# A change to a kernel

A Trainium2 kernel in Tile for eight cores. Each change is traced through the code before it is run; then its result is given, and at the end why.

## The inputs

From the reference program:

~~~python
kernel_name = 'mk_adaln_ffn_d1_seqx_r4_f331c0'
_drawn_inputs = setup_float32
def setup_float32(seed: int=0):
    np.random.seed(seed)
    _w = jnp.asarray
    def _rec_inputs():
        import jax
        import jax.numpy as jnp
        _rk = jax.random.key(0)
        x = -7.109e-05 + 0.9999 * jax.random.normal(jax.random.fold_in(_rk, 1), (16, 256, 256), jnp.float32)
        _lenS = 256 - jax.random.randint(jax.random.fold_in(_rk, 7), (16,), 0, max(1, 256 // 4) + 1, jnp.int32)
        _lenS2 = 256 - jax.random.randint(jax.random.fold_in(_rk, 8), (16,), 0, max(1, 256 // 4) + 1, jnp.int32)
        cond_1024 = 0.00386106 + 1.00199 * jax.random.normal(jax.random.fold_in(_rk, 11), (16, 256), jnp.float32)
        return (x, cond_1024)
    x, cond_1024 = _rec_inputs()
    def _L0_cond_setup():
        import jax, jax.numpy as jnp
        import numpy as np
        import math
        IN_F = 256
        OUT_F = 256
        B = 16
        L = 1024
        key = jax.random.key(0)
        k1, k2, k3 = jax.random.split(key, 3)
        Efou = jax.random.normal(k1, (B, L, IN_F), dtype=jnp.float32)
        y = jax.random.normal(k2, (B, IN_F), dtype=jnp.float32)
        weight = jax.random.normal(k3, (1, OUT_F, IN_F, 1), dtype=jnp.float32)
        return {'Efou': Efou, 'y': y, 'weight': weight}
    _L0_cond_all = _L0_cond_setup()
    _L0_cond_in = {k: v for k, v in _L0_cond_all.items() if k in ('weight',)}
    del _L0_cond_all
    def _L0_ffn_setup():
        import jax, jax.numpy as jnp
        import numpy as np
        NUM_EXPERTS = 8
        TOP_K = 2
        key = jax.random.key(0)
        ks = jax.random.split(key, 6)
        B, S, D, F = (2, 512, 256, 1024)
        E = NUM_EXPERTS
        sd = 1.0 / np.sqrt(D)
        sf = 1.0 / np.sqrt(F)
        return {'x': jax.random.normal(ks[0], (B, S, D), dtype=jnp.float32), 'gate_w': jax.random.normal(ks[1], (E, D), dtype=jnp.float32) * sd, 'w1': jax.random.uniform(ks[2], (F, E, D), dtype=jnp.float32, minval=-sd, maxval=sd), 'b1': jax.random.uniform(ks[3], (E, F), dtype=jnp.float32, minval=-sd, maxval=sd), 'w2': jax.random.uniform(ks[4], (D, E, F), dtype=jnp.float32, minval=-sf, maxval=sf), 'b2': jax.random.uniform(ks[5], (E, D), dtype=jnp.float32, minval=-sf, maxval=sf)}
    _L0_ffn_all = _L0_ffn_setup()
    _L0_ffn_in = {k: v for k, v in _L0_ffn_all.items() if k in ('gate_w', 'w1', 'b1', 'w2', 'b2')}
    del _L0_ffn_all
    return {'x': x, 'cond_1024': cond_1024, 'L0_cond_weight': _L0_cond_in['weight'], 'L0_ffn_gate_w': _L0_ffn_in['gate_w'], 'L0_ffn_w1': _L0_ffn_in['w1'], 'L0_ffn_b1': _L0_ffn_in['b1'], 'L0_ffn_w2': _L0_ffn_in['w2'], 'L0_ffn_b2': _L0_ffn_in['b2']}
def setup_float32(seed=0):
    import zlib
    import numpy as np
    out = dict(_drawn_inputs(seed))
    spreads = {}
    factors = {'L0_ffn_b1': 8.0, 'L0_ffn_b2': 6.725}
    for name, (base, spread) in spreads.items():
        noise = np.random.default_rng([zlib.crc32(name.encode()), seed]).standard_normal(out[name].shape)
        drawn = base * np.exp(spread * noise) if base else spread * noise
        out[name] = jnp.asarray(drawn.astype(out[name].dtype))
    for name, factor in factors.items():
        out[name] = (out[name] * factor).astype(out[name].dtype)
    return out
def setup_inputs():
    return {k: jnp.asarray(v).astype(jnp.bfloat16) for k, v in setup_float32(0).items()}
~~~

## The kernel

This version passes the check below.

~~~python
import concourse.bass as bass
from concourse import libnrt, mybir
BF = mybir.dt.bfloat16
F32 = mybir.dt.float32
ALU = mybir.AluOpType
AF = mybir.ActivationFunctionType
AX = mybir.AxisListType
GROUPS = [list(range(8))]
ALL = ("core_a", "core_b", "hbm")
WIN = ((0, 64), (0, 112), (32, 144), (48, 144))
BASE = 144
XS = 64
CHUNKS = ((0, 32), (32, 80), (80, 128), (128, 144))
KT = 16
WARM = 5
def input_shard_spec():
    return {
        "x": (ALL, None, None),
        "cond_1024": (ALL, None),
    }
def route_to_rank0(arm):
    base = arm.logical - arm.logical % 8
    dst = libnrt.PhysicalAddress.from_phys(libnrt.logical_to_physical_core_id(base, 0))
    def mask(r):
        return libnrt.get_dma_mask_from_physical(libnrt.logical_to_physical_core_id(base + r, 0), dst.phys)
    return dst, mask(arm.logical % 8), sum(mask(r).bit_count() for r in range(8))
def kernel(tc, ins, outs):
    nc = tc.nc
    PE, V, A, G = nc.tensor, nc.vector, nc.scalar, nc.gpsimd
    out = outs[0]
    x_d, y_d, w_d, g_d = ins["x"], ins["cond_1024"], ins["L0_cond_weight"], ins["L0_ffn_gate_w"]
    w1_d, b1_d, w2_d, b2_d = ins["L0_ffn_w1"], ins["L0_ffn_b1"], ins["L0_ffn_w2"], ins["L0_ffn_b2"]
    pid = nc.partition_id()
    nch = len(CHUNKS)
    with (
        tc.sbuf_pool(name="cst", bufs=1) as cst,
        tc.psum_pool(name="pmm", bufs=2) as pmm,
        tc.psum_pool(name="pl2", bufs=2) as pl2,
        tc.psum_pool(name="pac", bufs=2) as pac,
    ):
        def S(shape, dt, name):
            return cst.tile(shape, dt, name=name)
        wnat = S([128, 2, 256], BF, "wnat")
        yg = S([16, 256], BF, "yg")
        b1n = S([8, 128], BF, "b1n")
        x = S([128, 2, 2, 256], BF, "x")
        w1n = S([128, 8, 256], BF, "w1n")
        w2n = S([128, 2, 1024], BF, "w2n")
        b2a = S([8, 256], BF, "b2a")
        ident = S([128, 128], BF, "ident")
        ones = S([128, 512], BF, "ones")
        tri = S([128, 128], BF, "tri")
        iota = S([128, BASE + XS, 8], BF, "iota")
        earlier = S([128, 8, 8], F32, "earlier")
        mhalf = S([128, 4], F32, "mhalf")
        dcol = [S([128, 8, 2, hi - lo], BF, "d%d" % i) for i, (lo, hi) in enumerate(CHUNKS)]
        rcol = [S([128, 8, 2, hi - lo], BF, "r%d" % i) for i, (lo, hi) in enumerate(CHUNKS)]
        dsh = S([128, 8, 2, XS], BF, "dsh")
        rsh = S([128, 8, 2, XS], BF, "rsh")
        ysh = S([XS, 256], BF, "ysh")
        zsh = S([128, XS // KT, 256], BF, "zsh")
        ovf = S([128, 8], F32, "ovf")
        ovfs = S([128, 8, 8], F32, "ovfs")
        ngr = [(hi - lo) // KT for lo, hi in CHUNKS]
        ysb = [S([128, n, 256], BF, "y%d" % i) for i, n in enumerate(ngr)]
        zsb = [S([128, n, 256], BF, "z%d" % i) for i, n in enumerate(ngr)]
        xr = S([128, 4, 256], F32, "xr")
        ob = [S([128, 256], BF, "o%d" % t) for t in range(4)]
        fin = [S([128, 8, 256], BF, "f%d" % t) for t in range(4)]
        shared = [t[:] for t in (*rcol, *zsb, *fin, rsh, zsh, ovfs)]
        with (
            tc.collective(replica_groups=GROUPS, shared_outs=shared, sems=2 * nch + 7) as cc,
            tc.manual_schedule(),
        ):
            sems = list(cc.sems)
            nc.sync.dma_start(out=wnat[:], in_=w_d[:].rearrange("z (t p) i u -> p t (z i u)", p=128))
            nc.scalar.dma_start(out=yg[0:2, :], in_=y_d[:])
            nc.sync.dma_start(out=x[:], in_=x_d[:].rearrange("b (t p) l -> p b t l", p=128))
            nc.scalar.dma_start(out=yg[2:10, :], in_=g_d[:])
            nc.sync.dma_start(out=w1n[:], in_=w1_d[:, bass.ds(pid, 1), :].rearrange("(t p) e d -> p t (e d)", p=128))
            nc.sync.dma_start(out=w2n[:], in_=w2_d[:, bass.ds(pid, 1), :].rearrange("(t p) e f -> p t (e f)", p=128))
            nc.sync.dma_start(out=b1n[:], in_=b1_d[bass.ds(pid, 1), :].rearrange("e (c p) -> (e c) p", p=128))
            nc.sync.dma_start(out=b2a[:], in_=b2_d[:])
            tiny = S([128, 1], F32, "tiny")
            V.memset(tiny[:], 0.0)
            A.activation(tiny[:], tiny[:], AF.Exp)
            V.memset(ident[:], 0.0)
            V.memset(ones[:], 1.0)
            V.memset(mhalf[:], -0.5)
            G.affine_select(out=ident[:], in_=ident[:], compare_op=ALU.not_equal, fill=1.0, base=0, pattern=[[-1, 128]], channel_multiplier=1)
            G.affine_select(out=tri[:], in_=ones[:, 0:128], compare_op=ALU.is_ge, fill=0.0, base=0, pattern=[[1, 128]], channel_multiplier=-1)
            G.iota(iota[:], [[1, BASE + XS], [0, 8]], base=1, channel_multiplier=0, allow_small_or_imprecise_dtypes=True)
            V.memset(earlier[:], 1.0)
            G.affine_select(out=earlier[:], in_=earlier[:], compare_op=ALU.is_gt, fill=0.0, base=0, pattern=[[1, 8], [-1, 8]], channel_multiplier=0)
            pd = pmm.tile([128, 512], F32, tag="mm", name="pd")
            for _ in range(WARM):
                PE.matmul(pd[:], ones[:, 0:128], ones[:], start=True, stop=True)
            pw = pac.tile([128, 2, 256], BF, tag="ac", name="pw")
            pyg = pac.tile([128, 2, 16], BF, tag="ac", name="pyg")
            for ih in range(2):
                for ot in range(2):
                    PE.transpose(pw[:, ih, ot * 128:(ot + 1) * 128], wnat[:, ot, ih * 128:(ih + 1) * 128], ident[:])
            for ih in range(2):
                PE.transpose(pyg[:, ih, 0:10], yg[0:10, ih * 128:(ih + 1) * 128], ident[0:10, 0:10])
            wT = S([128, 2, 256], BF, "wT")
            wsq = S([128, 2, 256], BF, "wsq")
            ygT = S([128, 2, 10], F32, "ygT")
            gTb = S([128, 2, 8], BF, "gTb")
            y2 = S([128, 2, 2], BF, "y2")
            V.tensor_copy(out=wT[:], in_=pw[:])
            A.activation(wsq[:], wT[:], AF.Square)
            V.tensor_copy(out=gTb[:], in_=pyg[:, :, 2:10])
            V.tensor_copy(out=ygT[:], in_=pyg[:, :, 0:10])
            px = [pmm.tile([128, 2, 256], BF, tag="mm", name="px%d" % b) for b in range(2)]
            xT = [S([128, 2, 256], BF, "xT%d" % b) for b in range(2)]
            xy = S([128, 2, 2, 256], BF, "xy")
            for b in range(2):
                for lh in range(2):
                    for ih in range(2):
                        PE.transpose(px[b][:, lh, ih * 128:(ih + 1) * 128], x[:, b, ih, lh * 128:(lh + 1) * 128], ident[:])
            V.tensor_copy(out=xT[0][:], in_=px[0][:])
            A.copy(out=xT[1][:], in_=px[1][:])
            V.tensor_tensor(out=y2[:], in0=ygT[:, :, 0:2], in1=ygT[:, :, 0:2], op=ALU.mult)
            for ih in range(2):
                V.tensor_scalar(out=xy[:, ih, 0, :], in0=x[:, 0, ih, :], scalar1=ygT[:, ih, 0:1], scalar2=None, op0=ALU.mult)
                A.activation(xy[:, ih, 1, :], x[:, 1, ih, :], AF.Copy, scale=ygT[:, ih, 1:2])
            sma = pl2.tile([128, 4, 256], F32, tag="l2", name="sma")
            smb = pl2.tile([128, 4, 256], F32, tag="l2", name="smb")
            pv = sma[:, 0, 0:32].rearrange("p (b i e) -> p b i e", b=2, i=2)
            pl = sma[:, 2, 0:32].rearrange("p (t e) -> p t e", t=4)
            pn = smb[:, 0, 0:4].rearrange("p (o b) -> p o b", o=2)
            pp = smb[:, 2, 0:32].rearrange("p (t e) -> p t e", t=4)
            def gate_part(b):
                for ih in range(2):
                    for lh in range(2):
                        PE.matmul(pv[:, b, ih, :], xT[b][:, lh, ih * 128:(ih + 1) * 128], gTb[:, lh, :], start=(lh == 0), stop=(lh == 1))
            gate_part(0)
            for ot in range(2):
                for ih in range(2):
                    PE.matmul(pn[:, ot, :], wsq[:, ih, ot * 128:(ot + 1) * 128], y2[:, ih, :], start=(ih == 0), stop=(ih == 1))
            gate_part(1)
            nrm = S([128, 4], F32, "nrm")
            dn = S([128, 4], F32, "dn")
            V.tensor_scalar(out=nrm[:].rearrange("p (b o) -> p o b", b=2), in0=pn, scalar1=256e-8, scalar2=None, op0=ALU.add)
            G.tensor_tensor(out=dn[:], in0=nrm[:], in1=mhalf[:], op=ALU.pow)
            vy = S([128, 2, 2, 8], F32, "vy")
            vhi = S([128, 2, 2, 8], BF, "vhi")
            vlo = S([128, 2, 2, 8], BF, "vlo")
            ybc = ygT[:, :, 0:2].rearrange("p i b -> p b i").unsqueeze(3).to_broadcast([128, 2, 2, 8])
            V.tensor_tensor(out=vhi[:], in0=pv, in1=ybc, op=ALU.mult)
            V.tensor_tensor(out=vy[:], in0=pv, in1=ybc, op=ALU.mult)
            V.tensor_tensor(out=vlo[:], in0=vy[:], in1=vhi[:], op=ALU.subtract)
            for t in range(4):
                b, ot = divmod(t, 2)
                for ih in range(2):
                    PE.matmul(pl[:, t, :], wT[:, ih, ot * 128:(ot + 1) * 128], vhi[:, b, ih, :], start=(t == 0 and ih == 0), stop=False, skip_group_check=True)
            for t in range(4):
                b, ot = divmod(t, 2)
                for ih in range(2):
                    PE.matmul(pl[:, t, :], wT[:, ih, ot * 128:(ot + 1) * 128], vlo[:, b, ih, :], start=False, stop=(ih == 1), skip_group_check=True)
            srt = S([128, 4, 8], F32, "srt")
            mask = S([128, 4, 8], BF, "mask")
            posb = S([128, 4, 8], BF, "posb")
            lg = S([128, 4, 8], F32, "lg")
            ex = S([128, 4, 8], F32, "ex")
            for t in range(4):
                V.max(out=srt[:, t, :], in_=pl[:, t, :])
            V.tensor_tensor(out=mask[:], in0=pl, in1=srt[:, :, 1:2].to_broadcast([128, 4, 8]), op=ALU.is_ge)
            h = S([128, 4, 256], BF, "h")
            ph = [pac.tile([128, 2, 256], F32, tag="ac", name="ph%d" % ot) for ot in range(2)]
            for ot in range(2):
                for ih in range(2):
                    PE.matmul(ph[ot][:], wT[:, ih, ot * 128:(ot + 1) * 128], xy[:, ih, :, :], start=(ih == 0), stop=(ih == 1))
            PE.matmul(pp, tri[:], mask[:], start=True, stop=False)
            for u in range(3):
                n = 3 - u
                PE.matmul(pp[:, u + 1:4, :], ones[:, 0:128], mask[:, u, :].unsqueeze(1).to_broadcast([128, n, 8]), start=False, stop=(u == 2))
            pc = smb[:, 3, 0:8]
            for t in range(4):
                PE.matmul(pc, ones[:, 0:128], mask[:, t, :], start=(t == 0), stop=(t == 3), skip_group_check=True)
            def tokens(ot, b):
                A.activation(h[:, 2 * b + ot, :], ph[ot][:, b, :], AF.Copy, scale=dn[:, 2 * b + ot:2 * b + ot + 1])
            tokens(0, 0)
            tokens(1, 0)
            tokens(0, 1)
            tokens(1, 1)
            V.tensor_copy(out=lg[:], in_=pl)
            V.tensor_tensor(out=ex[:], in0=lg[:], in1=srt[:, :, 0:1].to_broadcast([128, 4, 8]), op=ALU.subtract)
            V.tensor_tensor(out=posb[:], in0=pp, in1=mask[:], op=ALU.mult)
            V.tensor_scalar(out=ovf[:], in0=pc, scalar1=float(BASE), scalar2=0.0, op0=ALU.subtract, op1=ALU.max)
            inc = cc.remote_dma_broadcast_einops(ovfs[:], ovf[:], remote_sem=sems[2 * nch + 6], repeat="R p f -> S p R f")
            cc_wait_ovf = inc
            w1T = S([128, 2, 1024], BF, "w1T")
            w2T = S([128, 8, 256], BF, "w2T")
            b1T = S([128, 8], F32, "b1T")
            def w1_transpose(dh):
                p1 = pmm.tile([128, 1024], BF, tag="mm", name="p1")
                for fc in range(8):
                    PE.transpose(p1[:, fc * 128:(fc + 1) * 128], w1n[:, fc, dh * 128:(dh + 1) * 128], ident[:])
                return p1
            def w2_transpose(hf):
                p2 = pac.tile([128, 4, 256], BF, tag="ac", name="p2")
                for fc in range(4):
                    for dh in range(2):
                        PE.transpose(p2[:, fc, dh * 128:(dh + 1) * 128], w2n[:, dh, (4 * hf + fc) * 128:(4 * hf + fc + 1) * 128], ident[:])
                return p2
            def w2_out(hf, p2):
                V.tensor_copy(out=w2T[:, 4 * hf:4 * hf + 4, :], in_=p2[:])
            P = [S([128, hi - lo, 8], BF, "P%d" % t) for t, (lo, hi) in enumerate(WIN)]
            def one_hot(ci, tiles=range(4)):
                lo, hi = CHUNKS[ci]
                for t in tiles:
                    wl, wh = WIN[t]
                    a, b = max(lo, wl), min(hi, wh)
                    if a < b:
                        V.tensor_tensor(out=P[t][:, a - wl:b - wl, :], in0=iota[:, a:b, :], in1=posb[:, t, :].unsqueeze(1).to_broadcast([128, b - a, 8]), op=ALU.is_equal)
            Psh = S([128, XS, 8], BF, "Psh")
            posx = S([128, 8], BF, "posx")
            offp = S([128, 8, 8], F32, "offp")
            off = S([128, 8], F32, "off")
            def one_hot_shared():
                cc.wait_inc(sems[2 * nch + 6], cc_wait_ovf, acquire=[ovfs[:]])
                V.tensor_tensor(out=offp[:], in0=ovfs[:].rearrange("p r e -> p e r"), in1=earlier[:, bass.ds(pid, 1), :].to_broadcast([128, 8, 8]), op=ALU.mult)
                V.tensor_reduce(out=off[:], in_=offp[:], axis=AX.X, op=ALU.add)
                V.tensor_tensor(out=off[:], in0=off[:], in1=posb[:, 3, :], op=ALU.add)
                V.scalar_tensor_tensor(out=posx[:], in0=posb[:, 3, :], scalar=BASE + 0.5, in1=off[:], op0=ALU.is_gt, op1=ALU.mult)
                V.tensor_tensor(out=Psh[:], in0=iota[:, BASE:BASE + XS, :], in1=posx[:].unsqueeze(1).to_broadcast([128, XS, 8]), op=ALU.is_equal)
            def gather_shared(dh):
                pg = pac.tile([128, 64, 8], F32, tag="ac", name="pg")
                PE.matmul(pg[:, 0:XS, :], h[:, 3, dh * 128:(dh + 1) * 128], Psh[:], start=True, stop=True)
                V.tensor_copy(out=dsh[:, :, dh, :], in_=pg[:, 0:XS, :].rearrange("p c e -> p e c"))
            rs = [S([128, n, 2, XS], BF, "rs%d" % n) for n in (4, 2, 1)]
            def dispatch_shared():
                inc = cc.remote_dma_broadcast_einops(
                    rsh[:].rearrange("p r a b -> p r (a b)"), dsh[:].rearrange("p r a b -> p r (a b)"),
                    remote_sem=sems[2 * nch + 4], rearrange="R p S f -> S p R f")
                cc.wait_inc(sems[2 * nch + 4], inc, acquire=[rsh[:]])
            def sum_shared():
                V.tensor_tensor(out=rs[0][:], in0=rsh[:, 0:4], in1=rsh[:, 4:8], op=ALU.add)
                V.tensor_tensor(out=rs[1][:], in0=rs[0][:, 0:2], in1=rs[0][:, 2:4], op=ALU.add)
                V.tensor_tensor(out=rs[2][:], in0=rs[1][:, 0:1], in1=rs[1][:, 1:2], op=ALU.add)
            pgt = {}
            def gather(ci, dh, pool, tag):
                lo, hi = CHUNKS[ci]
                n = hi - lo
                order = sorted((t for t, (wl, wh) in enumerate(WIN) if max(lo, wl) < min(hi, wh)), key=lambda t: (max(lo, WIN[t][0]) - min(hi, WIN[t][1]), t))
                assert WIN[order[0]][0] <= lo and WIN[order[0]][1] >= hi
                pg = pool.tile([128, 64, 8] if tag == "ac" else [128, 128, 8], F32, tag=tag, name="pg")
                pgt[ci, dh] = pg
                for k, t in enumerate(order):
                    wl, wh = WIN[t]
                    a, b = max(lo, wl), min(hi, wh)
                    PE.matmul(pg[:, a - lo:b - lo, :], h[:, t, dh * 128:(dh + 1) * 128], P[t][:, a - wl:b - wl, :], start=(k == 0), stop=(k == len(order) - 1))
            def gather_out(ci, dh, eng):
                n = CHUNKS[ci][1] - CHUNKS[ci][0]
                (A.copy if eng else V.tensor_copy)(out=dcol[ci][:, :, dh, :], in_=pgt[ci, dh][:, 0:n, :].rearrange("p c e -> p e c"))
            def dispatch(ci):
                inc = cc.remote_dma_broadcast_einops(
                    rcol[ci][:].rearrange("p r a b -> p r (a b)"), dcol[ci][:].rearrange("p r a b -> p r (a b)"),
                    remote_sem=sems[ci], rearrange="R p S f -> S p R f")
                cc.wait_inc(sems[ci], inc, acquire=[rcol[ci][:]])
            rep = S([128, 4, 8], F32, "rep")
            sm = S([128, 4], F32, "sm")
            top = S([128, 4, 8], F32, "top")
            prb = S([128, 4, 8], BF, "prb")
            def softmax():
                V.memset(srt[:, :, 2:8], 3.0e38)
                for t in range(4):
                    V.match_replace(out=rep[:, t, :], in_to_replace=srt[:, t, :], in_values=lg[:, t, :], imm_value=-3.0e38)
                V.tensor_tensor(out=top[:], in0=rep[:], in1=lg[:], op=ALU.not_equal)
                V.tensor_reduce(out=sm[:], in_=ex[:], axis=AX.X, op=ALU.add)
                V.reciprocal(sm[:], sm[:])
                V.tensor_tensor(out=ex[:], in0=ex[:], in1=sm[:].unsqueeze(2).to_broadcast([128, 4, 8]), op=ALU.mult)
                V.tensor_tensor(out=prb[:], in0=ex[:], in1=top[:], op=ALU.mult)
            prT = S([8, 4, 128], BF, "prT")
            def probs_T():
                pt = pac.tile([8, 4, 128], BF, tag="ac", name="ppT")
                for t in range(4):
                    PE.transpose(pt[:, t, :], prb[:, t, :], ident[:])
                V.tensor_copy(out=prT[:], in_=pt[:])
            one_hot(0)
            V.tensor_tensor(out=ex[:], in0=ex[:], in1=dn[:].unsqueeze(2).to_broadcast([128, 4, 8]), op=ALU.mult)
            A.activation(ex[:], ex[:], AF.Exp)
            p1a = w1_transpose(0)
            pb = pl2.tile([128, 4, 512], BF, tag="l2", name="pb")
            PE.transpose(pb[:, 0, 0:8], b1n[0:8, :], ident[0:8, 0:8])
            V.tensor_copy(out=w1T[:, 0, :], in_=p1a[:])
            gather(0, 0, pac, "ac")
            gather(0, 1, pac, "ac")
            p1b = w1_transpose(1)
            gather_out(0, 0, 0)
            gather_out(0, 1, 1)
            dispatch(0)
            A.activation(tiny[:], tiny[:], AF.Gelu_apprx_tanh)
            V.tensor_copy(out=b1T[:], in_=pb[:, 0, 0:8])
            nsh = XS // KT
            kts = [list(range(wl // KT, wh // KT)) for wl, wh in WIN]
            Sc = [S([128, len(kts[t]) + (nsh if t == 3 else 0), 128], BF, "S%d" % t) for t in range(4)]
            PWs = S([128, XS * 8], BF, "PWs")
            PW = [S([128, (wh - wl) * 8], BF, "PW%d" % t) for t, (wl, wh) in enumerate(WIN)]
            def weights(t):
                wl, wh = WIN[t]
                V.tensor_tensor(out=PW[t][:].rearrange("p (c e) -> p c e", e=8), in0=P[t][:], in1=prb[:, t, :].unsqueeze(1).to_broadcast([128, wh - wl, 8]), op=ALU.mult)
                if t == 3:
                    V.tensor_tensor(out=PWs[:].rearrange("p (c e) -> p c e", e=8), in0=Psh[:], in1=prb[:, 3, :].unsqueeze(1).to_broadcast([128, XS, 8]), op=ALU.mult)
            def weights_T_shared():
                ps = pac.tile([128, 8, 128], BF, tag="ac", name="pS")
                for k in range(nsh):
                    PE.transpose(ps[:, k, :], PWs[:, k * 128:(k + 1) * 128], ident[:])
                V.tensor_copy(out=Sc[3][:, len(kts[3]):, :], in_=ps[:, 0:nsh, :])
            def weights_T(t):
                n = len(kts[t])
                ps = pac.tile([128, 8, 128], BF, tag="ac", name="pS")
                for k in range(n):
                    PE.transpose(ps[:, k, :], PW[t][:, k * 128:(k + 1) * 128], ident[:])
                V.tensor_copy(out=Sc[t][:, 0:n, :], in_=ps[:, 0:n, :])
            hid = [S([128, 8, (hi - lo) * 8], BF, "hid%d" % i) for i, (lo, hi) in enumerate(CHUNKS)]
            l2acc = {}
            def l1(ci, fc):
                n = CHUNKS[ci][1] - CHUNKS[ci][0]
                ps = pmm.tile([128, 512], F32, tag="mm", name="ps")
                for dh in range(2):
                    PE.matmul(ps[:, 0:8 * n].rearrange("p (s c) -> p s c", s=8), w1T[:, dh, fc * 128:(fc + 1) * 128], rcol[ci][:, :, dh, :], start=(dh == 0), stop=(dh == 1))
                A.activation(hid[ci][:, fc, :].rearrange("p (c s) -> p c s", s=8), ps[:, 0:8 * n].rearrange("p (s c) -> p c s", s=8), AF.Gelu_apprx_tanh, bias=b1T[:, fc:fc + 1])
            def l2(ci, fc, groups):
                if fc == 0 and ci not in l2acc:
                    l2acc[ci] = pl2.tile([128, 4, 256], F32, tag="l2", name="po")
                for g in groups:
                    PE.matmul(l2acc[ci][:, g, :], hid[ci][:, fc, g * 128:(g + 1) * 128], w2T[:, fc, :], start=(fc == 0 and g % 2 == 0), stop=(fc == 7), skip_group_check=True)
            def l2_out(ci, g0, g1, eng):
                (A.copy if eng else V.tensor_copy)(out=ysb[ci][:, g0:g1, :], in_=l2acc[ci][:, g0:g1, :])
            hsh = S([128, 8, XS], BF, "hsh")
            def l1_shared(fc):
                ps = pmm.tile([128, 512], F32, tag="mm", name="ps")
                for dh in range(2):
                    PE.matmul(ps[:, 0:XS], w1T[:, dh, fc * 128:(fc + 1) * 128], rs[2][:, 0, dh, :], start=(dh == 0), stop=(dh == 1))
                A.activation(hsh[:, fc, :], ps[:, 0:XS], AF.Gelu_apprx_tanh, bias=b1T[:, fc:fc + 1])
            def l2_shared(fc):
                if fc == 0:
                    l2acc["sh"] = pl2.tile([128, 4, 256], F32, tag="l2", name="po")
                PE.matmul(l2acc["sh"][0:XS, 0, :], hsh[:, fc, :], w2T[:, fc, :], start=(fc == 0), stop=(fc == 7))
            def back_shared():
                V.tensor_copy(out=ysh[:, 0:144], in_=l2acc["sh"][0:XS, 0, 0:144])
                A.copy(out=ysh[:, 144:256], in_=l2acc["sh"][0:XS, 0, 144:256])
                inc = cc.remote_dma_broadcast_einops(zsh[:], ysh[:], remote_sem=sems[2 * nch + 5], repeat="R (k c) f -> S (c R) k f", sizes={"k": nsh, "c": KT})
                cc.wait_inc(sems[2 * nch + 5], inc, acquire=[zsh[:]])
            def send_back(ci):
                inc = cc.remote_dma_broadcast_einops(
                    zsb[ci][:], ysb[ci][:], remote_sem=sems[nch + ci], rearrange="R (c S) k f -> S (c R) k f", sizes={"c": 16, "S": 8, "R": 8})
                cc.wait_inc(sems[nch + ci], inc, acquire=[zsb[ci][:]])
            acc = {}
            def combine(t, kt_list, end=False):
                if t not in acc:
                    if t < 2:
                        acc[t] = pac.tile([128, 256], F32, tag="ac", name="pa")[:]
                    else:
                        pa = pac.tile([128, 2, 256], F32, tag="ac", name="pa")
                        acc[2], acc[3] = pa[:, 0], pa[:, 1]
                    for u in (2, 3) if t >= 2 else (t,):
                        PE.matmul(acc[u], prT[:, u, :], b2a[:], start=(u != 3), stop=False, skip_group_check=True)
                for kt in kt_list:
                    c = kt * KT
                    ci = next(i for i, (lo, hi) in enumerate(CHUNKS) if lo <= c < hi)
                    PE.matmul(acc[t], Sc[t][:, kt - kts[t][0], :], zsb[ci][:, (c - CHUNKS[ci][0]) // KT, :], start=False, stop=(t < 3 and kt == kts[t][-1]), skip_group_check=True)
            def combine_shared():
                for k in range(nsh):
                    PE.matmul(acc[3], Sc[3][:, len(kts[3]) + k, :], zsh[:, k, :], start=False, stop=(k == nsh - 1), skip_group_check=True)
            def finish(t):
                b, ot = divmod(t, 2)
                V.tensor_tensor(out=ob[t][:], in0=acc[t], in1=xr[:, t, :], op=ALU.add)
                for arm in tc.SwitchCoreId([mybir.EngineType.Pool, mybir.EngineType.SP], n=128):
                    dst, mask, total = route_to_rank0(arm)
                    cc.remote_dma(fin[t][:, arm.logical % 8, :], ob[t][:], remote_sem=sems[2 * nch + t], dma_engine_mask=mask, pid=dst.pnc, routing_id=dst.rid)
                    if arm.logical % 8 == 0:
                        cc.wait_inc(sems[2 * nch + t], total, acquire=[fin[t][:]])
                        nc.sync.dma_start(
                            out=out[:].rearrange("(r b) (o p) d -> b o p r d", b=2, p=128)[b, ot], in_=fin[t][:])
            bad = S([128, 4, 8], F32, "bad")
            badl = S([128, 4, 8], F32, "badl")
            pbad = S([128, 4, 8], F32, "pbad")
            nbad = S([128, 1], F32, "nbad")
            nbadb = S([128, 1], BF, "nbadb")
            flag = S([1, 1], mybir.dt.int32, "flag")
            def overflow_flag_v():
                for t, (wl, wh) in enumerate(WIN):
                    hi_pos, hi = (posx[:], BASE + XS) if t == 3 else (posb[:, t, :], wh)
                    V.scalar_tensor_tensor(out=bad[:, t, :], in0=hi_pos, scalar=hi + 0.5, in1=top[:, t, :], op0=ALU.is_gt, op1=ALU.mult)
                    if wl:
                        V.scalar_tensor_tensor(out=badl[:, t, :], in0=posb[:, t, :], scalar=wl + 0.5, in1=top[:, t, :], op0=ALU.is_lt, op1=ALU.mult)
                        V.tensor_tensor(out=bad[:, t, :], in0=bad[:, t, :], in1=badl[:, t, :], op=ALU.add)
                V.tensor_reduce(out=nbad[:], in_=bad[:].rearrange("p t e -> p (t e)"), axis=AX.X, op=ALU.add)
                V.tensor_copy(out=nbadb[:], in_=nbad[:])
                V.tensor_tensor(out=pbad[:], in0=ex[:], in1=bad[:], op=ALU.mult)
            def overflow_flag_pe():
                pf = pac.tile([1, 1], F32, tag="ac", name="pf")
                PE.matmul(pf[:], nbadb[:], ones[:, 0:1], start=True, stop=True)
                V.tensor_copy(out=flag[:], in_=pf[:])
            def overflow():
                n = nc.values_load(flag[0:1, 0:1], min_val=0, max_val=4096)
                with tc.If(n > 0):
                    hT = S([128, 2, 512], BF, "hT")
                    w1f = S([128, 8, 256], BF, "w1f")
                    w2f = S([128, 2, 1024], BF, "w2f")
                    b1f = S([128, 8], BF, "b1f")
                    b1g = S([128, 8], F32, "b1g")
                    w1g = S([128, 2, 1024], BF, "w1g")
                    w2g = S([128, 8, 256], BF, "w2g")
                    hf = S([128, 8, 512], BF, "hf")
                    pwt = S([128, 4], F32, "pwt")
                    def turn(dst, srcs):
                        pt = pac.tile([128, 4, 128], BF, tag="ac", name="pt")
                        for k, s in enumerate(srcs):
                            PE.transpose(pt[:, k, :], s, ident[:])
                        V.tensor_copy(out=dst, in_=pt[:].rearrange("p a b -> p (a b)"))
                    for dh in range(2):
                        turn(hT[:, dh, :], [h[:, t, dh * 128:(dh + 1) * 128] for t in range(4)])
                    with tc.For_i(0, 8) as e:
                        nc.sync.dma_start(out=w1f[:], in_=w1_d[:, bass.ds(e, 1), :].rearrange("(t p) e d -> p t (e d)", p=128))
                        nc.sync.dma_start(out=w2f[:], in_=w2_d[:, bass.ds(e, 1), :].rearrange("(t p) e f -> p t (e f)", p=128))
                        nc.sync.dma_start(out=b1f[:], in_=b1_d[bass.ds(e, 1), :].rearrange("e (c p) -> p (e c)", p=128))
                        V.tensor_copy(out=b1g[:], in_=b1f[:])
                        V.tensor_copy(out=pwt[:], in_=pbad[:, :, bass.ds(e, 1)].rearrange("p t e -> p (t e)"))
                        for dh in range(2):
                            for q in range(2):
                                turn(w1g[:, dh, q * 512:(q + 1) * 512], [w1f[:, 4 * q + k, dh * 128:(dh + 1) * 128] for k in range(4)])
                        for q in range(4):
                            turn(w2g[:, 2 * q:2 * q + 2, :].rearrange("p a b -> p (a b)"), [w2f[:, k % 2, (2 * q + k // 2) * 128:(2 * q + k // 2 + 1) * 128] for k in range(4)])
                        for fc in range(8):
                            p1 = pac.tile([128, 512], F32, tag="ac", name="q1")
                            for dh in range(2):
                                PE.matmul(p1[:], w1g[:, dh, fc * 128:(fc + 1) * 128], hT[:, dh, :], start=(dh == 0), stop=(dh == 1))
                            A.activation(hf[:, fc, :], p1[:], AF.Gelu_apprx_tanh, bias=b1g[:, fc:fc + 1])
                        for t in range(4):
                            p2 = pac.tile([128, 256], F32, tag="ac", name="q2")
                            for fc in range(8):
                                PE.matmul(p2[:], hf[:, fc, t * 128:(t + 1) * 128], w2g[:, fc, :], start=(fc == 0), stop=(fc == 7))
                            V.scalar_tensor_tensor(out=xr[:, t, :], in0=p2[:], scalar=pwt[:, t:t + 1], in1=xr[:, t, :], op0=ALU.mult, op1=ALU.add)
            steps = [(ci, fc) for ci in range(nch) for fc in range(8)]
            def back(ci, engs):
                for g, e in enumerate(engs):
                    l2_out(ci, g, g + 1, e)
                send_back(ci)
            def back(ci, engs):
                for g, e in enumerate(engs):
                    l2_out(ci, g, g + 1, e)
                send_back(ci)
            one_hot(1)
            V.tensor_copy(out=w1T[:, 1, :], in_=p1b[:])
            gather(1, 0, pac, "ac")
            gather_out(1, 0, 0)
            l1(0, 0)
            one_hot(2)
            gather(1, 1, pac, "ac")
            gather_out(1, 1, 0)
            dispatch(1)
            l1(0, 1)
            l1(0, 2)
            p2a = w2_transpose(0)
            w2_out(0, p2a)
            l1(0, 3)
            p2b = w2_transpose(1)
            w2_out(1, p2b)
            l1(0, 4)
            gather(2, 0, pl2, "l2")
            gather_out(2, 0, 0)
            l1(0, 5)
            gather(2, 1, pl2, "l2")
            gather_out(2, 1, 0)
            dispatch(2)
            l1(0, 6)
            l2(0, 0, (0, 1))
            l1(0, 7)
            l2(0, 1, (0, 1))
            one_hot(3)
            one_hot_shared()
            def extra(ci, fc):
                if (ci, fc) == (0, 2):
                    gather(3, 0, pac, "ac")
                    gather(3, 1, pac, "ac")
                    gather_out(3, 0, 0)
                    gather_out(3, 1, 0)
                    dispatch(3)
                if (ci, fc) == (0, 4):
                    gather_shared(0)
                    gather_shared(1)
                    dispatch_shared()
                if (ci, fc) == (0, 7):
                    back(0, (0, 0))
                    softmax()
                    weights(0)
                    weights(1)
                if (ci, fc) == (1, 1):
                    probs_T()
                    weights(2)
                    weights(3)
                    sum_shared()
                    overflow_flag_v()
                    G.tensor_copy(out=xr[:].rearrange("p t d -> p (t d)"), in_=x[:].rearrange("p b o d -> p (b o d)"))
                if (ci, fc) == (1, 2):
                    weights_T(0)
                if (ci, fc) == (1, 4):
                    weights_T(1)
                if (ci, fc) == (1, 5):
                    overflow_flag_pe()
                if (ci, fc) == (1, 6):
                    weights_T(2)
                if (ci, fc) == (1, 7):
                    back(1, (0, 1, 0))
                if ci == 2:
                    l1_shared(fc)
                if (ci, fc) == (2, 0):
                    weights_T(3)
                if (ci, fc) == (2, 1):
                    weights_T_shared()
                if (ci, fc) == (2, 2):
                    overflow()
                if (ci, fc) == (2, 4):
                    combine(0, kts[0])
                    finish(0)
                if (ci, fc) == (2, 5):
                    combine(1, range(0, 5))
                if (ci, fc) == (2, 6):
                    combine(2, range(2, 5))
                    combine(3, range(3, 5))
                if (ci, fc) == (2, 7):
                    back(2, (0, 1, 0))
            seq = [(0, fc) for fc in range(2, 8)] + [(ci, fc) for ci in range(1, nch) for fc in range(8)]
            ahead = [(ci, fc) for ci in range(1, nch) for fc in range(8)]
            ai = 0
            for ci, fc in seq:
                if (ci > 0 or fc >= 6) and ai < len(ahead):
                    l1(*ahead[ai])
                    ai += 1
                l2(ci, fc, range(ngr[ci]))
                extra(ci, fc)
            back(3, (0,))
            for fc in range(4):
                l2_shared(fc)
            combine(1, (5, 6))
            finish(1)
            for fc in range(4, 8):
                l2_shared(fc)
            back_shared()
            combine(2, (5, 6, 7))
            combine(3, (5, 6, 7))
            combine(2, (8,))
            finish(2)
            combine(3, (8,))
            combine_shared()
            finish(3)
~~~

## The check

Each version is built for the chip and then run in the instruction-level simulator with its race detector on. The run must end, and the outputs must be finite and agree with the reference within bounds. A version can fail by a data race, a semaphore race, a deadlock, NaN or inf, wrong values, a read of memory that it has not written, or a refusal by the build. The simulator fills memory that was never written with NaN and refuses most reads of bytes that still belong to an earlier tile. Tile gives a tile its slot at its first write; tiles of one tag take their slots in the order in which the code first writes them, while other ready work may be reordered; a deadlock over slots is found when the kernel is built.

## Change 1, to the kernel above

~~~diff
--- before.py
+++ after.py
@@ -10,7 +10,7 @@
 WIN = ((0, 64), (0, 112), (32, 144), (48, 144))
 BASE = 144
 XS = 64
-CHUNKS = ((0, 32), (32, 80), (80, 128), (128, 144))
+CHUNKS = ((0, 32), (32, 80), (80, 112), (112, 144))
 KT = 16
 WARM = 5
 def input_shard_spec():
@@ -198,14 +198,15 @@
                 for fc in range(8):
                     PE.transpose(p1[:, fc * 128:(fc + 1) * 128], w1n[:, fc, dh * 128:(dh + 1) * 128], ident[:])
                 return p1
+            p2 = {}
             def w2_transpose(hf):
-                p2 = pac.tile([128, 4, 256], BF, tag="ac", name="p2")
-                for fc in range(4):
+                if hf == 0:
+                    p2[0] = pl2.tile([128, 8, 256], BF, tag="l2", name="p2")
+                for fc in range(4 * hf, 4 * hf + 4):
                     for dh in range(2):
-                        PE.transpose(p2[:, fc, dh * 128:(dh + 1) * 128], w2n[:, dh, (4 * hf + fc) * 128:(4 * hf + fc + 1) * 128], ident[:])
-                return p2
-            def w2_out(hf, p2):
-                V.tensor_copy(out=w2T[:, 4 * hf:4 * hf + 4, :], in_=p2[:])
+                        PE.transpose(p2[0][:, fc, dh * 128:(dh + 1) * 128], w2n[:, dh, fc * 128:(fc + 1) * 128], ident[:])
+            def w2_out(q, eng):
+                (A.copy if eng else V.tensor_copy)(out=w2T[:, 2 * q:2 * q + 2, :], in_=p2[0][:, 2 * q:2 * q + 2, :])
             P = [S([128, hi - lo, 8], BF, "P%d" % t) for t, (lo, hi) in enumerate(WIN)]
             def one_hot(ci, tiles=range(4)):
                 lo, hi = CHUNKS[ci]
@@ -228,7 +229,7 @@
             def gather_shared(dh):
                 pg = pac.tile([128, 64, 8], F32, tag="ac", name="pg")
                 PE.matmul(pg[:, 0:XS, :], h[:, 3, dh * 128:(dh + 1) * 128], Psh[:], start=True, stop=True)
-                V.tensor_copy(out=dsh[:, :, dh, :], in_=pg[:, 0:XS, :].rearrange("p c e -> p e c"))
+                (A.copy if dh else V.tensor_copy)(out=dsh[:, :, dh, :], in_=pg[:, 0:XS, :].rearrange("p c e -> p e c"))
             rs = [S([128, n, 2, XS], BF, "rs%d" % n) for n in (4, 2, 1)]
             def dispatch_shared():
                 inc = cc.remote_dma_broadcast_einops(
@@ -330,11 +331,14 @@
             def l2_out(ci, g0, g1, eng):
                 (A.copy if eng else V.tensor_copy)(out=ysb[ci][:, g0:g1, :], in_=l2acc[ci][:, g0:g1, :])
             hsh = S([128, 8, XS], BF, "hsh")
-            def l1_shared(fc):
-                ps = pmm.tile([128, 512], F32, tag="mm", name="ps")
-                for dh in range(2):
-                    PE.matmul(ps[:, 0:XS], w1T[:, dh, fc * 128:(fc + 1) * 128], rs[2][:, 0, dh, :], start=(dh == 0), stop=(dh == 1))
-                A.activation(hsh[:, fc, :], ps[:, 0:XS], AF.Gelu_apprx_tanh, bias=b1T[:, fc:fc + 1])
+            psh = {}
+            def l1_shared():
+                psh[0] = pac.tile([128, 8, 64], F32, tag="ac", name="psh")
+                for fc in range(8):
+                    for dh in range(2):
+                        PE.matmul(psh[0][:, fc, 0:XS], w1T[:, dh, fc * 128:(fc + 1) * 128], rs[2][:, 0, dh, :], start=(dh == 0), stop=(dh == 1))
+            def gelu_shared(fc):
+                A.activation(hsh[:, fc, :], psh[0][:, fc, 0:XS], AF.Gelu_apprx_tanh, bias=b1T[:, fc:fc + 1])
             def l2_shared(fc):
                 if fc == 0:
                     l2acc["sh"] = pl2.tile([128, 4, 256], F32, tag="l2", name="po")
@@ -446,85 +450,95 @@
                 send_back(ci)
             one_hot(1)
             V.tensor_copy(out=w1T[:, 1, :], in_=p1b[:])
+            w2_transpose(0)
             gather(1, 0, pac, "ac")
             gather_out(1, 0, 0)
+            w2_transpose(1)
+            one_hot(2)
             l1(0, 0)
-            one_hot(2)
             gather(1, 1, pac, "ac")
-            gather_out(1, 1, 0)
+            gather_out(1, 1, 1)
             dispatch(1)
+            w2_out(0, 0)
+            w2_out(1, 0)
             l1(0, 1)
             l1(0, 2)
-            p2a = w2_transpose(0)
-            w2_out(0, p2a)
+            w2_out(2, 1)
+            gather(2, 0, pac, "ac")
+            gather_out(2, 0, 0)
             l1(0, 3)
-            p2b = w2_transpose(1)
-            w2_out(1, p2b)
-            l1(0, 4)
-            gather(2, 0, pl2, "l2")
-            gather_out(2, 0, 0)
-            l1(0, 5)
-            gather(2, 1, pl2, "l2")
+            w2_out(3, 1)
+            gather(2, 1, pac, "ac")
             gather_out(2, 1, 0)
             dispatch(2)
+            l1(0, 4)
+            l2(0, 0, (0, 1))
+            l1(0, 5)
+            l2(0, 1, (0, 1))
             l1(0, 6)
-            l2(0, 0, (0, 1))
+            l2(0, 2, (0, 1))
             l1(0, 7)
-            l2(0, 1, (0, 1))
+            l2(0, 3, (0, 1))
             one_hot(3)
             one_hot_shared()
             def extra(ci, fc):
-                if (ci, fc) == (0, 2):
+                if (ci, fc) == (0, 5):
                     gather(3, 0, pac, "ac")
                     gather(3, 1, pac, "ac")
                     gather_out(3, 0, 0)
                     gather_out(3, 1, 0)
                     dispatch(3)
-                if (ci, fc) == (0, 4):
-                    gather_shared(0)
-                    gather_shared(1)
-                    dispatch_shared()
                 if (ci, fc) == (0, 7):
                     back(0, (0, 0))
                     softmax()
+                if (ci, fc) == (1, 0):
+                    gather_shared(0)
                     weights(0)
+                if (ci, fc) == (1, 1):
+                    gather_shared(1)
+                    dispatch_shared()
+                    G.tensor_copy(out=xr[:].rearrange("p t d -> p (t d)"), in_=x[:].rearrange("p b o d -> p (b o d)"))
                     weights(1)
-                if (ci, fc) == (1, 1):
+                if (ci, fc) == (1, 3):
+                    weights_T(0)
+                    weights(2)
+                    overflow_flag_v()
+                if (ci, fc) == (1, 4):
                     probs_T()
-                    weights(2)
                     weights(3)
+                if (ci, fc) == (1, 5):
+                    weights_T(1)
                     sum_shared()
-                    overflow_flag_v()
-                    G.tensor_copy(out=xr[:].rearrange("p t d -> p (t d)"), in_=x[:].rearrange("p b o d -> p (b o d)"))
-                if (ci, fc) == (1, 2):
-                    weights_T(0)
-                if (ci, fc) == (1, 4):
-                    weights_T(1)
-                if (ci, fc) == (1, 5):
+                if (ci, fc) == (1, 6):
                     overflow_flag_pe()
-                if (ci, fc) == (1, 6):
-                    weights_T(2)
                 if (ci, fc) == (1, 7):
                     back(1, (0, 1, 0))
-                if ci == 2:
-                    l1_shared(fc)
+                    weights_T(2)
                 if (ci, fc) == (2, 0):
+                    overflow()
+                    l1_shared()
+                if ci == 2 and 1 <= fc <= 4:
+                    gelu_shared(2 * fc - 2)
+                    gelu_shared(2 * fc - 1)
+                if (ci, fc) == (2, 1):
                     weights_T(3)
-                if (ci, fc) == (2, 1):
+                if (ci, fc) == (2, 3):
                     weights_T_shared()
-                if (ci, fc) == (2, 2):
-                    overflow()
-                if (ci, fc) == (2, 4):
+                if (ci, fc) == (2, 5):
                     combine(0, kts[0])
                     finish(0)
-                if (ci, fc) == (2, 5):
+                if (ci, fc) == (2, 7):
+                    back(2, (0, 1))
+                if (ci, fc) == (3, 0):
                     combine(1, range(0, 5))
-                if (ci, fc) == (2, 6):
+                if (ci, fc) == (3, 2):
                     combine(2, range(2, 5))
+                if (ci, fc) == (3, 3):
                     combine(3, range(3, 5))
-                if (ci, fc) == (2, 7):
-                    back(2, (0, 1, 0))
-            seq = [(0, fc) for fc in range(2, 8)] + [(ci, fc) for ci in range(1, nch) for fc in range(8)]
+                if (ci, fc) == (3, 4):
+                    combine(1, (5, 6))
+                    finish(1)
+            seq = [(0, fc) for fc in range(4, 8)] + [(ci, fc) for ci in range(1, nch) for fc in range(8)]
             ahead = [(ci, fc) for ci in range(1, nch) for fc in range(8)]
             ai = 0
             for ci, fc in seq:
@@ -533,18 +547,14 @@
                     ai += 1
                 l2(ci, fc, range(ngr[ci]))
                 extra(ci, fc)
-            back(3, (0,))
-            for fc in range(4):
-                l2_shared(fc)
-            combine(1, (5, 6))
-            finish(1)
-            for fc in range(4, 8):
+            back(3, (0, 1))
+            for fc in range(8):
                 l2_shared(fc)
             back_shared()
-            combine(2, (5, 6, 7))
-            combine(3, (5, 6, 7))
-            combine(2, (8,))
+            combine(2, (5, 6))
+            combine(3, (5, 6))
+            combine(2, (7, 8))
             finish(2)
-            combine(3, (8,))
+            combine(3, (7, 8))
             combine_shared()
             finish(3)
~~~

### Trace

1. Hunks in order.
 - `CHUNKS` becomes widths 32, 48, 32, 32; this touches `dcol`, `rcol`, `ysb`, `zsb`, `hid`, `ngr`.
 - `w2_transpose` fills one tile `[128, 8, 256]` BF on tag `l2` instead of two on `ac`; `w2_out` copies quarters on V or A.
 - `gather_shared` uses A for `dh` 1.
 - `l1_shared` becomes one tile `psh` `[128, 8, 64]` F32 on `ac` plus `gelu_shared(fc)`.
 - The main sequence moves: gathers of chunk 2 go to `ac`, `seq` starts at (0, 4), and `weights`, `probs_T`, `overflow`, `combine` and the shared steps move.
 - The tail is regrouped into `(5, 6)` and `(7, 8)`.

2. Sizes. The widths sum to 32+48+32+32 = 144, as before. `ngr` is 2, 3, 2, 2 = 9, as against 2+3+3+1 = 9. The SBUF tiles that depend on it therefore keep their total. Each pool keeps its slot size: `ac` at 2 KiB, `mm` at 2 KiB, `l2` at 4 KiB, times two each, which is 8 banks. `p2` takes 8·256·2 = 4096 bytes and `psh` takes 8·64·4 = 2048 bytes; both fit.

3. Does the assert in `gather` hold? Chunk 2 is (80, 112): tile 0 ends at 64; tiles 1, 2 and 3 each overlap by 32, so `order[0]` is 1, and WIN (0, 112) covers it exactly. Chunk 3 is (112, 144): tile 1 has 112 < 112 false; tile 2 comes first with (32, 144). Chunk 1 is unchanged. The first matmul thus covers all n columns with `start`, and later ones add inside it. Output is 32·8·4 = 1 KiB, one bank.

4. Are `P` columns written before use? `one_hot(1)` precedes `gather(1, 0)`; `one_hot(2)` now stands before `l1(0, 0)` and `gather(2, 0)`; `one_hot(3)` and `one_hot_shared` stand before the loop, while `gather(3, ...)` runs at (0, 5) and `gather_shared` at (1, 0) and (1, 1). `weights(0)` at (1, 0) follows `softmax()` at (0, 7), which writes `prb`. All names have their writers.

5. Tag `l2` in write order: `sma`, `smb`, `pb`, `p2`, `l2acc[0]`, `[1]`, `[2]`, `[3]`, `sh`. `p2` needs `smb`, whose last readers are the V lines for `posb` and `ovf`, earlier in the code. `l2acc[0]` needs `pb`, released by the `b1T` copy. `l2acc[1]`, at (1, 0), needs `p2`, released by `w2_out(3, 1)` before `l1(0, 4)`'s successors. `l2acc[2]` needs `back(0)` at (0, 7); `[3]` needs `back(1)` at (1, 7); `sh` needs `back(2)` at (2, 7). Every release precedes its claimant.

6. Is `w2T` complete in time? Quarters 0 and 1 are copied before `l1(0, 1)`; `l2(0, 0..3)` reads `w2T[:, 0..3]`. Quarters 2 and 3 are copied on A before `l1(0, 4)`, and the first read of `w2T[:, 4]` is at (0, 4) in the loop. Four transposes-worth of `fc` (512 bytes each) fill a bank, so `p2` spans two banks without a piece crossing. PE writing fc 4..7 and V reading fc 0..3 use separate banks, and same-bank pairs of one tile are ordered by the dependency tracking.

7. Loop coverage. Before the loop `l2(0, 0..3)` run; `seq` then gives (0, 4)..(0, 7), so no `fc` is skipped or repeated. `ahead` begins at (0, 6) with `l1(1, 0)`; at (1, 0) it does `l1(1, 2)`, at (2, 0) `l1(2, 2)`, at (3, 5) `l1(3, 7)`. Each `hid` column of chunks 1 to 3 is made two trips before its use. `back` engine tuples have 2, 3, 2, 2 entries, matching `ngr`. V and A read halves of one bank in `back(2, (0, 1))`; these are accesses to one tile, which the tracking serializes.

8. `psh` groups. `start=(dh == 0)` on fc 1 clears the bank's written bits, perhaps spoiling fc 0? The pair for fc 0 has already finished with `stop` at dh 1. The Trainium skill, "PSUM — Partial Sum Buffer", says that `first_mm` clears bits over the bank, not data; so the finished columns stay readable. No two groups are open together. `rs[2]` comes from `sum_shared()` at (1, 5), after the wait on `rsh` at (1, 1).

9. Tag `ac` around `psh`. Order: `pS`(0), `ppT`, `pS`(1), `pf`, `pS`(2), the tiles in `overflow`, `psh`, `pS`(3), shared `pS`, `acc[0]`. `psh` stays live from (2, 0) to `gelu_shared(7)` at (2, 4), while two more tiles are claimed at (2, 1) and (2, 3). Could the shared `pS` wait on `psh`? PE would stop before `l1` at (2, 4), whose gelu stands in front of `gelu_shared(6)` on A: a cycle under strict rotation and strict order. Slots, however, come from a free pool, and `pS`(3) is freed by its own V copy into `Sc[3]` at (2, 1), needing nothing from `psh`. The shared tile takes that slot.

10. Later `ac` claims. `acc[0]` at (2, 5) follows both `gelu_shared(7)` and the shared copy. `acc[1]` at (3, 0) takes the other slot; the pair `acc[2]`/`acc[3]` at (3, 2) needs `acc[0]` released by `finish(0)` at (2, 5). `acc[1]` lasts to `finish(1)` at (3, 4), and nothing else claims.

11. `overflow()` at (2, 0): `flag` is written at (1, 6), `pbad` at (1, 3) after `posx`, `top` and `ex`; `xr` is copied on G at (1, 1), before any add. Its `ac` tiles come before `psh`, so none is squeezed to one slot.

12. Combine indices. kt 5 and 6 are c = 80 and 96, in `zsb[2]` groups 0 and 1; kt 7 and 8 are 112 and 128, in `zsb[3]` groups 0 and 1. `combine(1, (5, 6))` at (3, 4) follows `back(2)` at (2, 7). Tile 0 uses kt 0..3, tile 1 uses 0..6, tile 2 uses 2..8, tile 3 uses 3..8: each once. `stop` falls at 6 for tile 1 and 8 for tile 2; tile 3 ends in `combine_shared`. `Sc[3]` and `prT` are written at (2, 1), (2, 3) and (1, 4), before them.

13. Semaphores. Indices depend on `nch`, still 4, each used once. Across cores the sends keep one common order: no send of chunk 0 waits on a later one, and `dispatch_shared` after `back(0)` needs only local data. No wait was deleted.

14. Operands: the new A copies read PSUM and write BF in SBUF, which is allowed; G still touches only SBUF in the `xr` copy.

15. Weighing. No fault stands. The riskiest new access is the long-lived `psh` on the two-slot `ac` tag; it is closed by the copy `V.tensor_copy(out=Sc[t][:, 0:n, :], in_=ps[:, 0:n, :])`, which frees the other slot. The remaining risk is a slot deadlock there. The forecast is that the version passes.

Verdict before the run: it passes the check (chance of passing: 82 in 100).

### Result

The version passed the check.

## Why change 1 passed

A near version deadlocked:

~~~text
concourse.bass_interp.DeadlockException: Deadlock detected!
Tile pt_715 (needed by I-705, BassTileConditionalBlock from kernel.py::404) is waiting for a slot of tag 'ac' of pool 'pac' (bufs=2); only 1 of that tag's slots is held (by psh_650), but this control-flow block can't start until as many are free as its body uses.
If the tiles on a line above must be live at the same time, raise bufs= for their tag or give some of them another tag.
Core 0, ins I-865, InstMatmult from kernel.py::324 deadlocked waiting for instruction I-705, BassTileConditionalBlock from kernel.py::404 to start in instruction I-865
[cut]
~~~

From that version to this one:

~~~diff
--- before.py
+++ after.py
@@ -516,4 +516,5 @@
                     weights_T(2)
                 if (ci, fc) == (2, 0):
+                    overflow()
                     l1_shared()
                 if ci == 2 and 1 <= fc <= 4:
@@ -522,6 +523,4 @@
                 if (ci, fc) == (2, 1):
                     weights_T(3)
-                if (ci, fc) == (2, 2):
-                    overflow()
                 if (ci, fc) == (2, 3):
                     weights_T_shared()
~~~

The change could most easily have broken at `overflow()` on tag `ac`, which has `bufs=2`. Its `with tc.If(n > 0):` body takes `pt`, `q1` and `q2` tiles there. The rule comes from the message: the block "can't start until as many are free as its body uses". One free slot was not enough.

In this version `overflow()` stands directly before `l1_shared()` at (2, 0). By then `pf` has been released by the `flag` copy and the tile of `weights_T(2)` by its `V.tensor_copy` into `Sc[2]`. Both slots come free before `psh` makes its first write.

The near version kept `overflow()` at (2, 2). `psh` was already written at (2, 0), and after the two calls at (2, 2) `gelu_shared` had covered fc 0 to 3 only. Columns 4 to 7 come at (2, 3) and (2, 4), behind the block. So the block waited for the slot of `psh`, while the readers that free it were queued behind the block (likely: the message does not name them). It does name `pt_715`, the holder `psh_650`, and the matmul I-865 waiting for block I-705 to start. The two runs differ only in where `overflow()` stands.

On a chip. No chip run of this version is shown, and a pass in the simulator leaves that open.

The trace in hindsight. The forecast was right. Step 11 decided it: "Its `ac` tiles come before `psh`, so none is squeezed to one slot" is the ordering whose absence stopped the near version. It does not state that the block needs its slots free before it can start. Step 15 ranked a neighbouring place first, `psh` against the two later transposed tiles; step 9 closes that, since the copy into `Sc[3]` frees a slot independently of `psh`. Step 13 is false in one clause: `dispatch_shared` does not need only local data, because `Psh` is built from `posx`, which `one_hot_shared` computes from the peers' counts in `ovfs`. The forecast is untouched, since every core sends `ovf` before `dispatch(0)` and that send waits on no later one. Recounted: `ngr` sums to 9, `ahead[10]` is (2, 2), and `l1(3, 7)` falls at (3, 5). The pass settles the slot doubts of steps 5, 9 and 10.

To carry over. When a tile that lives across several trips is put on a tag all of whose slots a conditional block needs for other tiles, check that the block comes before that tile's first write or after its last read. As the message puts it for tag `ac`, the block can't start until as many of that tag's slots are free as its body uses.
